# A change to a kernel

A Trainium2 kernel in Tile for eight cores. Each change is traced through the code before it is run; then its result is given, and at the end why.

## The inputs

From the reference program:

~~~python
kernel_name = 'mk_flamingo_gated_d1_seqx_r2_df3764'
~~~

The reference program's inputs, by name, type and shape, before any split over the cores:

~~~text
x: bfloat16 [16, 256, 512]
ctx_1024: bfloat16 [16, 256, 512]
g_xattn: bfloat16 [1]
g_ffn: bfloat16 [1]
L0_xattn_Wq: bfloat16 [512, 512]
L0_xattn_Wkv: bfloat16 [512, 1024]
L0_ffn_gate_w: bfloat16 [512, 8]
L0_ffn_gate_b: bfloat16 [8]
L0_ffn_w1: bfloat16 [8, 512, 512]
L0_ffn_b1: bfloat16 [8, 512]
L0_ffn_w2: bfloat16 [8, 512, 512]
L0_ffn_b2: bfloat16 [8, 512]
L0_ffn_w3: bfloat16 [8, 512, 512]
L0_ffn_b3: bfloat16 [8, 512]
~~~

## The kernel

This version passes the check below.

~~~python
from contextlib import ExitStack
from concourse import mybir
import concourse.bass as bass
from concourse.masks import make_identity
F32 = mybir.dt.float32
I32 = mybir.dt.int32
BF = mybir.dt.bfloat16
FH = mybir.dt.float16
AF = mybir.ActivationFunctionType
OP = mybir.AluOpType
AX = mybir.AxisListType
ET = mybir.EngineType
E = 8
SL = 56
BLK = 5 * SL
NCOL = 288
NG = 2
DC = 16 * SL
ALL = [list(range(8))]
def input_shard_spec():
    r = ("core_a", "core_b", "hbm")
    return {"x": (r, None, None), "ctx_1024": (r, None, None)}
def kernel(tc, ins, outs):
    nc = tc.nc
    out = outs[0][:].flatten_outer_dims()
    x = ins["x"][:].flatten_outer_dims()
    ctx = ins["ctx_1024"][:].flatten_outer_dims()
    scale = 512 ** -0.5
    with ExitStack() as st:
        cst = st.enter_context(tc.tile_pool(name="cst", bufs=1))
        sm = st.enter_context(tc.tile_pool(name="sm", bufs=4))
        ps = st.enter_context(tc.tile_pool(name="ps", bufs=1, space=bass.MemoryType.PSUM))
        def T(shape, dt, name):
            return cst.tile(shape, dt, name=name)
        def pmm(name="mm"):
            return ps.tile([128, 512], F32, tag="mm", name=name, bufs=5)
        def ptp(shape, dt):
            return ps.tile(shape, dt, tag="tp", name="tp", bufs=3)
        xs = T([128, 4, 512], BF, "xs")
        cs = T([128, 4, 512], BF, "cs")
        wq = T([128, 4, 512], BF, "wq")
        wkv = T([128, 4, 1024], BF, "wkv")
        gw = T([128, 4, 8], BF, "gw")
        g2 = T([128, 2], BF, "g2")
        brow = T([12, 128], BF, "brow")
        wkvd = ins["L0_xattn_Wkv"][:].rearrange("(c p) d -> p c d", p=128)
        def rows(t, b):
            return t[256 * b : 256 * b + 256, :].rearrange("(c p) d -> p c d", p=128)
        nc.sync.dma_start(out=cs[:, 0:2, :], in_=rows(ctx, 0))
        nc.scalar.dma_start(out=xs[:, 0:2, :], in_=rows(x, 0))
        nc.sync.dma_start(out=wkv[:, :, 0:512], in_=wkvd[:, :, 0:512])
        nc.scalar.dma_start(out=wq[:], in_=ins["L0_xattn_Wq"][:].rearrange("(c p) d -> p c d", p=128))
        nc.sync.dma_start(out=wkv[:, :, 512:1024], in_=wkvd[:, :, 512:1024])
        nc.sync.dma_start(out=xs[:, 2:4, :], in_=rows(x, 1))
        nc.sync.dma_start(out=cs[:, 2:4, :], in_=rows(ctx, 1))
        for i, n in enumerate(("g_xattn", "g_ffn")):
            nc.sync.dma_start(out=g2[:, i : i + 1], in_=ins[n][:].unsqueeze(0).to_broadcast([128, 1]))
        nc.sync.dma_start(out=gw[:], in_=ins["L0_ffn_gate_w"][:].rearrange("(c p) e -> p c e", p=128))
        pid = nc.sync.partition_id()
        for i, n in enumerate(("L0_ffn_b1", "L0_ffn_b2", "L0_ffn_b3")):
            nc.sync.dma_start(out=brow[4 * i : 4 * i + 4, :], in_=ins[n][:][bass.ds(pid, 1), :].rearrange("e (c p) -> (e c) p", p=128))
        W = {}
        for l in (1, 2, 3):
            W[l] = T([128, 4, 512], BF, f"w{l}")
            nc.sync.dma_start(out=W[l][:], in_=ins[f"L0_ffn_w{l}"][:][bass.ds(pid, 1), :, :].rearrange("e (c p) d -> p (e c) d", p=128))
        idf = T([128, 128], F32, "idf")
        idb = T([128, 128], BF, "idb")
        idh = T([128, 128], FH, "idh")
        make_identity(nc, idf[:])
        nc.vector.tensor_copy(out=idb[:], in_=idf[:])
        nc.vector.tensor_copy(out=idh[:], in_=idf[:])
        mhalf = T([128, 1], F32, "mhalf")
        nc.vector.memset(mhalf[:], -0.5)
        ones = T([128, 128], FH, "ones")
        half = T([128, 128], BF, "half")
        nc.vector.memset(ones[:], 1.0)
        nc.vector.memset(half[:], 0.5)
        upper = T([128, 128], BF, "upper")
        nc.gpsimd.affine_select(out=upper[:], in_=ones[:], pattern=[[1, 128]], compare_op=OP.is_gt, fill=0.0, base=0, channel_multiplier=-1)
        iota = T([128, SL], FH, "iota")
        nc.gpsimd.iota(iota[:], pattern=[[1, SL]], base=-1024, channel_multiplier=0, allow_small_or_imprecise_dtypes=True)
        tg = T([128, 2], F32, "tg")
        nc.scalar.activation(out=tg[:], in_=g2[:], func=AF.Tanh)
        dense, send, recv, every = [], [], [], []
        for b in range(2):
            dense.append(T([128, 5, DC], BF, f"dense{b}"))
            send.append(T([128, 8, 2, 5, SL], BF, f"send{b}"))
            recv.append(T([128, 8, 2, 5, SL], BF, f"recv{b}"))
            every.append(T([128, 8, 2, 512], BF, f"every{b}"))
            nc.gpsimd.memset(dense[b][:], 0.0)
        cnts = [T([128, 2, 8], I32, f"cnts{b}") for b in range(2)]
        rcnt = [T([128, 8, 2], I32, f"rcnt{b}") for b in range(2)]
        one16 = T([1, 16], F32, "one16")
        nc.vector.memset(one16[:], 1.0)
        indp = T([128, 4, 32], BF, "indp")
        nc.gpsimd.memset(indp[:], 0.0)
        indT = T([128, 128], BF, "indT")
        indall = T([128, 8, 128], BF, "indall")
        vacc = T([128, 4, 2 * NG], F32, "vacc")
        vown = T([128, 4], F32, "vown")
        vall = T([128, 8, 4], F32, "vall")
        vrep = T([128, 4, 4, 32], F32, "vrep")
        nc.gpsimd.memset(vrep[:], 0.0)
        bias = T([128, 3, 4], F32, "bias")
        nb3 = T([128, 4], F32, "nb3")
        h = T([128, 4, 512], FH, "h")
        hT = T([128, 4, 512], FH, "hT")
        cT = T([128, 4, 512], BF, "cT")
        qT = T([128, 4, 512], FH, "qT")
        kT = T([128, 4, 512], FH, "kT")
        v = T([128, 4, 512], FH, "v")
        P = T([128, 4, 256], FH, "P")
        PT = T([128, 2, 2, 256], FH, "PT")
        x1b = T([128, 4, 512], BF, "x1b")
        h2 = T([128, 4, 512], FH, "h2")
        h2T = T([128, 4, 512], FH, "h2T")
        ind = T([128, 4, 8], BF, "ind")
        cc = st.enter_context(tc.collective(
            replica_groups=ALL, sems=8, stream="all",
            shared_outs=[t[:] for t in (*recv, *every, *rcnt, indall, vall)]))
        def bcast(i, dst, src, **pat):
            inc = cc.remote_dma_broadcast_einops(dst, src, remote_sem=cc.sems[i], **pat)
            cc.wait_inc(cc.sems[i], inc, acquire=[dst])
        def layernorm(src, dst):
            st6 = sm.tile([128, 6], F32, tag="st6", name="st6")
            mv = sm.tile([128, 2], F32, tag="mv", name="mv")
            rs = sm.tile([128, 1], F32, tag="rs", name="rs")
            nc.vector.bn_stats(out=st6[:], in_=src)
            nc.vector.bn_aggr(out=mv[:], in_=st6[:])
            nc.vector.tensor_scalar(out=rs[:], in0=mv[:, 1:2], scalar1=1e-5, scalar2=None, op0=OP.add)
            nc.gpsimd.tensor_tensor(out=rs[:], in0=rs[:], in1=mhalf[:], op=OP.pow)
            nc.vector.tensor_scalar(out=dst, in0=src, scalar1=mv[:, 0:1], scalar2=rs[:], op0=OP.subtract, op1=OP.mult)
        def transpose4(src, dst, c, ident, dt, copy):
            pt = ptp([128, 4, 128], dt)
            for k in range(4):
                nc.tensor.transpose(pt[:, k, :], src[:, c, 128 * k : 128 * k + 128], ident[:])
            copy(out=dst[:, :, 128 * c : 128 * c + 128], in_=pt[:])
        def project(w, w0, src, dst, b, copy):
            for o2 in range(2):
                p = pmm()
                for j in range(2):
                    o = w0 + 128 * (2 * o2 + j)
                    for k in range(4):
                        nc.tensor.matmul(p[:, 256 * j : 256 * j + 256], lhsT=w[:, k, o : o + 128], rhs=src[:, k, 256 * b : 256 * b + 256], start=(k == 0), stop=(k == 3))
                copy(out=dst[:, 2 * o2 : 2 * o2 + 2, 256 * b : 256 * b + 256], in_=p[:].rearrange("p (j t) -> p j t", j=2))
        def attention(b):
            for c in (2 * b, 2 * b + 1):
                transpose4(cs, cT, c, idb, BF, nc.scalar.copy)
                layernorm(xs[:, c, :], h[:, c, :])
            project(wkv, 0, cT, kT, b, nc.scalar.copy)
            for c in (2 * b, 2 * b + 1):
                transpose4(h, hT, c, idh, FH, nc.vector.tensor_copy)
            project(wq, 0, hT, qT, b, nc.vector.tensor_copy)
            p = pmm("sc")
            nmx = sm.tile([128, 2], F32, tag="nmx", name="nmx")
            rsum = sm.tile([128, 2], F32, tag="rsum", name="rsum")
            for j in range(2):
                q = 2 * b + j
                for o in range(4):
                    nc.tensor.matmul(p[:, 256 * j : 256 * j + 256], lhsT=qT[:, o, 128 * q : 128 * q + 128], rhs=kT[:, o, 256 * b : 256 * b + 256], start=(o == 0), stop=(o == 3))
            nc.vector.reduce_max(out=nmx[:], in_=p[:].rearrange("p (j k) -> p j k", j=2), axis=AX.X)
            nc.vector.tensor_scalar_mul(out=nmx[:], in0=nmx[:], scalar1=-scale)
            for j in range(2):
                nc.scalar.activation(out=P[:, 2 * b + j, :], in_=p[:, 256 * j : 256 * j + 256], func=AF.Exp, bias=nmx[:, j : j + 1], scale=scale, accum_out=rsum[:, j : j + 1])
            for c in (2 * b, 2 * b + 1):
                pv = pmm("pv")
                for k in range(4):
                    nc.tensor.matmul(pv[:], lhsT=cT[:, k, 128 * c : 128 * c + 128], rhs=wkv[:, k, 512:1024], start=(k == 0), stop=(k == 3))
                nc.scalar.copy(out=v[:, c, :], in_=pv[:])
            nc.vector.reciprocal(out=rsum[:], in_=rsum[:])
            nc.vector.tensor_scalar_mul(out=rsum[:], in0=rsum[:], scalar1=tg[:, 0:1])
            pt = ptp([128, 2, 2, 128], FH)
            for k in range(2):
                for j in range(2):
                    nc.tensor.transpose(pt[:, k, j, :], P[:, 2 * b + j, 128 * k : 128 * k + 128], idh[:])
            nc.vector.tensor_copy(out=PT[:, b], in_=pt[:].rearrange("p k j q -> p k (j q)"))
            for j in range(2):
                q = 2 * b + j
                pa = pmm("pa")
                for k in range(2):
                    nc.tensor.matmul(pa[:], lhsT=PT[:, b, k, 128 * j : 128 * j + 128], rhs=v[:, 2 * b + k, :], start=(k == 0), stop=(k == 1))
                x1f = sm.tile([128, 512], F32, tag="x1f", name="x1f", bufs=2)
                nc.vector.scalar_tensor_tensor(out=x1f[:], in0=pa[:], scalar=rsum[:, j : j + 1], in1=xs[:, q, :], op0=OP.mult, op1=OP.add)
                nc.scalar.copy(out=x1b[:, q, :], in_=x1f[:])
                layernorm(x1f[:], h2[:, q, :])
        def gate(b):
            for c in (2 * b, 2 * b + 1):
                transpose4(h2, h2T, c, idh, FH, nc.scalar.copy)
            lg = pmm("lg")
            for k in range(4):
                nc.tensor.matmul(lg[0:8, 0:256], lhsT=gw[:, k, :], rhs=h2T[:, k, 256 * b : 256 * b + 256], start=(k == 0), stop=(k == 3))
            lmx = sm.tile([8, 1], F32, tag="lmx", name="lmx")
            ls = sm.tile([8, 1], F32, tag="ls", name="ls")
            pr = sm.tile([8, 256], F32, tag="pr", name="pr", bufs=2)
            nc.vector.reduce_max(out=lmx[:], in_=lg[0:8, 0:256], axis=AX.X)
            nc.vector.tensor_scalar_mul(out=lmx[:], in0=lmx[:], scalar1=-1.0)
            nc.scalar.activation(out=pr[:], in_=lg[0:8, 0:256], func=AF.Exp, bias=lmx[:], scale=1.0, accum_out=ls[:])
            nc.vector.reciprocal(out=ls[:], in_=ls[:])
            nc.vector.tensor_scalar_mul(out=pr[:], in0=pr[:], scalar1=ls[:])
            pp = ptp([128, 2, 8], F32)
            for j in range(2):
                nc.tensor.transpose(pp[:, j, :], pr[:, 128 * j : 128 * j + 128], idf[0:8, 0:8])
            prt = sm.tile([128, 2, 8], F32, tag="prt", name="prt")
            nc.vector.tensor_copy(out=prt[:], in_=pp[:])
            m8 = sm.tile([128, 2, 8], F32, tag="m8", name="m8")
            for j in range(2):
                nc.vector.max(out=m8[:, j, :], in_=prt[:, j, :])
            ib = ind[:, 2 * b : 2 * b + 2, :]
            nc.vector.tensor_tensor(out=ib, in0=prt[:], in1=m8[:, :, 1:2].to_broadcast([128, 2, 8]), op=OP.is_ge)
            wtok = sm.tile([128, 2, 8], FH, tag="wtok", name="wtok")
            nc.vector.tensor_tensor(out=wtok[:], in0=prt[:], in1=ib, op=OP.mult)
            nc.gpsimd.tensor_copy(out=indp[:, 2 * b : 2 * b + 2, 0:8], in_=ib)
            pc = ptp([128, 2, 2, 8], F32)
            nc.tensor.matmul(pc[:, 0], lhsT=upper[:], rhs=ib, start=True, stop=True)
            nc.tensor.matmul(pc[:, 1], lhsT=half[:], rhs=ib, start=True, stop=True)
            nc.vector.tensor_scalar(out=cnts[b][:], in0=pc[:, 1], scalar1=SL / 2, scalar2=0.25, op0=OP.min, op1=OP.add)
            pos = sm.tile([128, 2, 8], FH, tag="pos", name="pos")
            nc.vector.scalar_tensor_tensor(out=pos[:], in0=ib, scalar=-1024.0, in1=pc[:, 0], op0=OP.mult, op1=OP.add)
            bcast(b, rcnt[b][:], cnts[b][:], rearrange="R p c S -> S p R c")
            for j in range(2):
                c = 2 * b + j
                S = sm.tile([128, 8, SL], FH, tag="S", name="S", bufs=2)
                WS = sm.tile([128, 8, SL], FH, tag="WS", name="WS", bufs=2)
                nc.vector.tensor_tensor(out=S[:], in0=iota[:].unsqueeze(1).to_broadcast([128, 8, SL]), in1=pos[:, j, :].unsqueeze(2).to_broadcast([128, 8, SL]), op=OP.is_equal)
                nc.gpsimd.tensor_tensor(out=WS[:], in0=S[:], in1=wtok[:, j, :].unsqueeze(2).to_broadcast([128, 8, SL]), op=OP.mult)
                for k in range(5):
                    p = pmm("sel")
                    if k < 4:
                        nc.tensor.matmul(p[:, 0 : 8 * SL], lhsT=h2[:, c, 128 * k : 128 * k + 128], rhs=S[:], start=True, stop=True)
                    else:
                        nc.tensor.matmul(p[:, 0 : 8 * SL], lhsT=ones[:], rhs=WS[:], start=True, stop=True)
                    (nc.scalar.copy if k % 2 else nc.vector.tensor_copy)(out=send[b][:, :, j, k, :], in_=p[:, 0 : 8 * SL].rearrange("p (e s) -> p e s", e=8))
            fl = lambda t: t[:].rearrange("p r c k s -> p r (c k s)")
            bcast(2 + b, fl(recv[b]), fl(send[b]), rearrange="R p S f -> S p R f")
        def compact(b):
            inc = sm.tile([1, 16], F32, tag="inc", name="inc")
            off = sm.tile([1, 16], I32, tag="off", name="off")
            rc = rcnt[b][0:1].rearrange("p r c -> p (r c)")
            nc.vector.tensor_tensor_scan(out=inc[:], data0=one16[:], data1=rc, initial=0.0, op0=OP.mult, op1=OP.add)
            nc.vector.tensor_tensor(out=inc[:], in0=inc[:], in1=rc, op=OP.subtract)
            nc.vector.tensor_scalar_mul(out=off[:], in0=inc[:], scalar1=2.0)
            _, offs = nc.values_load_multi_w_load_instructions(off[:], engines=[ET.DVE], min_val=0, max_val=DC - SL, skip_runtime_bounds_check_because="a sum of at most 15 counts, each clipped to SL")
            for i in range(16):
                nc.vector.tensor_copy(out=dense[b][:, :, bass.ds(offs[i], SL)], in_=recv[b][:, i // 2, i % 2])
        def experts(b):
            d = dense[b]
            h1 = [sm.tile([128, 4, NG * NCOL], BF, tag=f"h{l}", name=f"h{l}", bufs=2) for l in range(2)]
            wsum = sm.tile([128, 1], F32, tag="wsum", name="wsum")
            for l in range(2):
                src = (d, h1[0])[l]
                for g in range(NG):
                    for o in range(4):
                        p = pmm("ff")
                        for k in range(4):
                            nc.tensor.matmul(p[:, 0:NCOL], lhsT=W[l + 1][:, k, 128 * o : 128 * o + 128], rhs=src[:, k, NCOL * g : NCOL * g + NCOL], start=(k == 0), stop=(k == 3))
                        nc.scalar.activation(out=h1[l][:, o, NCOL * g : NCOL * g + NCOL], in_=p[:, 0:NCOL], func=AF.Relu, bias=bias[:, l, o : o + 1], scale=1.0)
            for g in range(NG):
                for o in range(4):
                    p = pmm("ff")
                    for k in range(4):
                        nc.tensor.matmul(p[:, 0:NCOL], lhsT=W[3][:, k, 128 * o : 128 * o + 128], rhs=h1[1][:, k, NCOL * g : NCOL * g + NCOL], start=(k == 0), stop=(k == 3))
                    junk = sm.tile([128, NCOL], BF, tag="junk", name="junk")
                    nc.vector.scalar_tensor_tensor(out=junk[:], in0=p[:, 0:NCOL], scalar=nb3[:, o : o + 1], in1=d[:, 4, NCOL * g : NCOL * g + NCOL], op0=OP.max, op1=OP.mult, accum_out=vacc[:, o, NG * b + g : NG * b + g + 1])
            nc.vector.reduce_sum(out=wsum[:], in_=d[:, 4, 0 : NG * NCOL], axis=AX.X)
            return wsum
        attention(0)
        bT = ptp([128, 12], BF)
        nc.tensor.transpose(bT[:], brow[:], idb[0:12, 0:12])
        nc.scalar.copy(out=bias[:].rearrange("p l c -> p (l c)"), in_=bT[:])
        nc.scalar.mul(out=nb3[:], in_=bT[:, 8:12], mul=-1.0)
        gate(0)
        attention(1)
        compact(0)
        gate(1)
        pit = ptp([128, 128], BF)
        nc.tensor.transpose(pit[:], indp[:].rearrange("p c e -> p (c e)"), idb[:])
        nc.scalar.copy(out=indT[:], in_=pit[:])
        bcast(4, indall[:], indT[:], repeat="R p f -> S p R f")
        for b in range(2):
            bcast(5 + b, every[b][:].rearrange("p r c d -> p r (c d)"), x1b[:, 2 * b : 2 * b + 2, :].rearrange("p c d -> p (c d)"), repeat="R p f -> S p R f")
        ws0 = experts(0)
        compact(1)
        ws1 = experts(1)
        wst = sm.tile([128, 1], F32, tag="wst", name="wst")
        nc.vector.tensor_add(out=wst[:], in0=ws0[:], in1=ws1[:])
        nc.vector.reduce_sum(out=vown[:], in_=vacc[:], axis=AX.X)
        nc.vector.scalar_tensor_tensor(out=vown[:], in0=bias[:, 2, :], scalar=wst[:], in1=vown[:], op0=OP.mult, op1=OP.add)
        bcast(7, vall[:], vown[:], repeat="R p f -> S p R f")
        nc.vector.tensor_copy(out=vrep[:, :, :, 0:8], in_=vall[:].rearrange("p e o -> p o e").unsqueeze(2).to_broadcast([128, 4, 4, 8]))
        vp = pmm("vp")
        for o in range(4):
            nc.tensor.transpose(vp[:, 128 * o : 128 * o + 128], vrep[:, o].rearrange("p g e -> p (g e)"), idf[:])
        vb = T([128, 512], BF, "vb")
        nc.vector.tensor_scalar_mul(out=vb[:], in0=vp[:], scalar1=tg[:, 1:2])
        for r in range(8):
            for c in range(4):
                i = 4 * r + c
                po = pmm("po")
                ob = sm.tile([128, 512], BF, tag="ob", name="ob", bufs=6)
                xr = every[c // 2][:, r, c % 2, :]
                nc.tensor.matmul(po[:], lhsT=indall[32 * c : 32 * c + 32, r, :], rhs=vb[32 * c : 32 * c + 32, :], start=True, stop=(i % 2 == 0))
                if i % 2 == 0:
                    nc.vector.tensor_tensor(out=ob[:], in0=po[:], in1=xr, op=OP.add)
                else:
                    nc.tensor.matmul(po[:], lhsT=idb[:], rhs=xr, start=False, stop=True)
                    nc.scalar.copy(out=ob[:], in_=po[:])
                t0 = 512 * r + 128 * c
                nc.sync.dma_start(out=out[t0 : t0 + 128, :], in_=ob[:])
~~~

## The check

Each version is built for the chip and then run in the instruction-level simulator with its race detector on. The run must end, and the outputs must be finite and agree with the reference within bounds. A version can fail by a data race, a semaphore race, a deadlock, NaN or inf, wrong values, a read of memory that it has not written, or a refusal by the build. The simulator fills memory that was never written with NaN and refuses most reads of bytes that still belong to an earlier tile. Tile gives a tile its slot at its first write; tiles of one tag take their slots in the order in which the code first writes them, while other ready work may be reordered; a deadlock over slots is found when the kernel is built.

## Change 1, to the kernel above

~~~diff
--- before.py
+++ after.py
@@ -13,9 +13,8 @@
 E = 8
 SL = 56
 BLK = 5 * SL
-NCOL = 288
-NG = 2
-DC = 16 * SL
+NCOL = 296
+DC = 8 * SL
 ALL = [list(range(8))]
 def input_shard_spec():
     r = ("core_a", "core_b", "hbm")
@@ -33,9 +32,9 @@
         def T(shape, dt, name):
             return cst.tile(shape, dt, name=name)
         def pmm(name="mm"):
-            return ps.tile([128, 512], F32, tag="mm", name=name, bufs=5)
+            return ps.tile([128, 512], F32, tag="mm", name=name, bufs=6)
         def ptp(shape, dt):
-            return ps.tile(shape, dt, tag="tp", name="tp", bufs=3)
+            return ps.tile(shape, dt, tag="tp", name="tp", bufs=2)
         xs = T([128, 4, 512], BF, "xs")
         cs = T([128, 4, 512], BF, "cs")
         wq = T([128, 4, 512], BF, "wq")
@@ -50,11 +49,11 @@
         nc.scalar.dma_start(out=xs[:, 0:2, :], in_=rows(x, 0))
         nc.sync.dma_start(out=wkv[:, :, 0:512], in_=wkvd[:, :, 0:512])
         nc.scalar.dma_start(out=wq[:], in_=ins["L0_xattn_Wq"][:].rearrange("(c p) d -> p c d", p=128))
-        nc.sync.dma_start(out=wkv[:, :, 512:1024], in_=wkvd[:, :, 512:1024])
-        nc.sync.dma_start(out=xs[:, 2:4, :], in_=rows(x, 1))
         nc.sync.dma_start(out=cs[:, 2:4, :], in_=rows(ctx, 1))
         for i, n in enumerate(("g_xattn", "g_ffn")):
-            nc.sync.dma_start(out=g2[:, i : i + 1], in_=ins[n][:].unsqueeze(0).to_broadcast([128, 1]))
+            nc.scalar.dma_start(out=g2[:, i : i + 1], in_=ins[n][:].unsqueeze(0).to_broadcast([128, 1]))
+        nc.sync.dma_start(out=xs[:, 2:4, :], in_=rows(x, 1))
+        nc.sync.dma_start(out=wkv[:, :, 512:1024], in_=wkvd[:, :, 512:1024])
         nc.sync.dma_start(out=gw[:], in_=ins["L0_ffn_gate_w"][:].rearrange("(c p) e -> p c e", p=128))
         pid = nc.sync.partition_id()
         for i, n in enumerate(("L0_ffn_b1", "L0_ffn_b2", "L0_ffn_b3")):
@@ -69,8 +68,6 @@
         make_identity(nc, idf[:])
         nc.vector.tensor_copy(out=idb[:], in_=idf[:])
         nc.vector.tensor_copy(out=idh[:], in_=idf[:])
-        mhalf = T([128, 1], F32, "mhalf")
-        nc.vector.memset(mhalf[:], -0.5)
         ones = T([128, 128], FH, "ones")
         half = T([128, 128], BF, "half")
         nc.vector.memset(ones[:], 1.0)
@@ -80,27 +77,32 @@
         iota = T([128, SL], FH, "iota")
         nc.gpsimd.iota(iota[:], pattern=[[1, SL]], base=-1024, channel_multiplier=0, allow_small_or_imprecise_dtypes=True)
         tg = T([128, 2], F32, "tg")
-        nc.scalar.activation(out=tg[:], in_=g2[:], func=AF.Tanh)
+        tgm = T([128, 4], F32, "tgm")
+        nc.vector.memset(tgm[:], 0.0)
+        m8 = [T([128, 2, 8], F32, f"m8{b}") for b in range(2)]
         dense, send, recv, every = [], [], [], []
         for b in range(2):
-            dense.append(T([128, 5, DC], BF, f"dense{b}"))
             send.append(T([128, 8, 2, 5, SL], BF, f"send{b}"))
             recv.append(T([128, 8, 2, 5, SL], BF, f"recv{b}"))
             every.append(T([128, 8, 2, 512], BF, f"every{b}"))
-            nc.gpsimd.memset(dense[b][:], 0.0)
+            dense.append([T([128, 5, DC], BF, f"dense{b}{j}") for j in range(2)])
         cnts = [T([128, 2, 8], I32, f"cnts{b}") for b in range(2)]
         rcnt = [T([128, 8, 2], I32, f"rcnt{b}") for b in range(2)]
-        one16 = T([1, 16], F32, "one16")
-        nc.vector.memset(one16[:], 1.0)
+        one8 = T([1, 8], F32, "one8")
+        nc.vector.memset(one8[:], 1.0)
         indp = T([128, 4, 32], BF, "indp")
+        vrep = T([128, 4, 4, 32], F32, "vrep")
         nc.gpsimd.memset(indp[:], 0.0)
+        nc.gpsimd.memset(vrep[:], 0.0)
+        for b in range(2):
+            for j in range(2):
+                nc.gpsimd.memset(dense[b][j][:, :, 0:NCOL], 0.0)
         indT = T([128, 128], BF, "indT")
         indall = T([128, 8, 128], BF, "indall")
-        vacc = T([128, 4, 2 * NG], F32, "vacc")
+        vacc = T([128, 4, 4], F32, "vacc")
         vown = T([128, 4], F32, "vown")
         vall = T([128, 8, 4], F32, "vall")
-        vrep = T([128, 4, 4, 32], F32, "vrep")
-        nc.gpsimd.memset(vrep[:], 0.0)
+        wsum = T([128, 4], F32, "wsum")
         bias = T([128, 3, 4], F32, "bias")
         nb3 = T([128, 4], F32, "nb3")
         h = T([128, 4, 512], FH, "h")
@@ -111,198 +113,300 @@
         v = T([128, 4, 512], FH, "v")
         P = T([128, 4, 256], FH, "P")
         PT = T([128, 2, 2, 256], FH, "PT")
+        dg = T([128, 4, 128], FH, "dg")
         x1b = T([128, 4, 512], BF, "x1b")
         h2 = T([128, 4, 512], FH, "h2")
         h2T = T([128, 4, 512], FH, "h2T")
         ind = T([128, 4, 8], BF, "ind")
+        wtok = T([128, 4, 8], FH, "wtok")
+        st.enter_context(tc.manual_schedule(engines={ET.PE, ET.Activation, ET.DVE, ET.Pool}))
         cc = st.enter_context(tc.collective(
             replica_groups=ALL, sems=8, stream="all",
             shared_outs=[t[:] for t in (*recv, *every, *rcnt, indall, vall)]))
         def bcast(i, dst, src, **pat):
             inc = cc.remote_dma_broadcast_einops(dst, src, remote_sem=cc.sems[i], **pat)
             cc.wait_inc(cc.sems[i], inc, acquire=[dst])
-        def layernorm(src, dst):
-            st6 = sm.tile([128, 6], F32, tag="st6", name="st6")
-            mv = sm.tile([128, 2], F32, tag="mv", name="mv")
-            rs = sm.tile([128, 1], F32, tag="rs", name="rs")
-            nc.vector.bn_stats(out=st6[:], in_=src)
-            nc.vector.bn_aggr(out=mv[:], in_=st6[:])
-            nc.vector.tensor_scalar(out=rs[:], in0=mv[:, 1:2], scalar1=1e-5, scalar2=None, op0=OP.add)
-            nc.gpsimd.tensor_tensor(out=rs[:], in0=rs[:], in1=mhalf[:], op=OP.pow)
-            nc.vector.tensor_scalar(out=dst, in0=src, scalar1=mv[:, 0:1], scalar2=rs[:], op0=OP.subtract, op1=OP.mult)
+        def mmgroup(out, pairs):
+            for i, (l, r) in enumerate(pairs):
+                nc.tensor.matmul(out, lhsT=l, rhs=r, start=(i == 0), stop=(i == len(pairs) - 1))
+        def stats(srcs, name):
+            st6 = sm.tile([128, 2, 6], F32, tag="st6", name="st6")
+            mv = sm.tile([128, 2, 2], F32, tag="mv", name="mv")
+            rs = sm.tile([128, 2], F32, tag="rs", name="rs")
+            for j in range(2):
+                nc.vector.bn_stats(out=st6[:, j, :], in_=srcs[j])
+                nc.vector.bn_aggr(out=mv[:, j, :], in_=st6[:, j, :])
+            nc.vector.tensor_scalar(out=rs[:], in0=mv[:, :, 1], scalar1=1e-5, scalar2=-0.5, op0=OP.add, op1=OP.pow)
+            return mv, rs
+        def normalize(dst, src, mv, rs, j):
+            nc.vector.tensor_scalar(out=dst, in0=src, scalar1=mv[:, j, 0:1], scalar2=rs[:, j : j + 1], op0=OP.subtract, op1=OP.mult)
         def transpose4(src, dst, c, ident, dt, copy):
             pt = ptp([128, 4, 128], dt)
             for k in range(4):
                 nc.tensor.transpose(pt[:, k, :], src[:, c, 128 * k : 128 * k + 128], ident[:])
             copy(out=dst[:, :, 128 * c : 128 * c + 128], in_=pt[:])
-        def project(w, w0, src, dst, b, copy):
+        def trC(c):
+            transpose4(cs, cT, c, idb, BF, nc.scalar.copy)
+        def ln1(b):
+            mv, rs = stats([xs[:, 2 * b + j, :] for j in range(2)], "l")
+            for j in range(2):
+                normalize(h[:, 2 * b + j, :], xs[:, 2 * b + j, :], mv, rs, j)
+        def trH(c):
+            transpose4(h, hT, c, idh, FH, nc.vector.tensor_copy)
+        def proj(w, src, dst, b, o2, copy):
+            p = pmm()
+            for j in range(2):
+                o = 128 * (2 * o2 + j)
+                mmgroup(p[:, 256 * j : 256 * j + 256], [(w[:, k, o : o + 128], src[:, k, 256 * b : 256 * b + 256]) for k in range(4)])
+            copy(out=dst[:, 2 * o2 : 2 * o2 + 2, 256 * b : 256 * b + 256], in_=p[:].rearrange("p (j t) -> p j t", j=2))
+        def K(b):
             for o2 in range(2):
-                p = pmm()
-                for j in range(2):
-                    o = w0 + 128 * (2 * o2 + j)
-                    for k in range(4):
-                        nc.tensor.matmul(p[:, 256 * j : 256 * j + 256], lhsT=w[:, k, o : o + 128], rhs=src[:, k, 256 * b : 256 * b + 256], start=(k == 0), stop=(k == 3))
-                copy(out=dst[:, 2 * o2 : 2 * o2 + 2, 256 * b : 256 * b + 256], in_=p[:].rearrange("p (j t) -> p j t", j=2))
-        def attention(b):
-            for c in (2 * b, 2 * b + 1):
-                transpose4(cs, cT, c, idb, BF, nc.scalar.copy)
-                layernorm(xs[:, c, :], h[:, c, :])
-            project(wkv, 0, cT, kT, b, nc.scalar.copy)
-            for c in (2 * b, 2 * b + 1):
-                transpose4(h, hT, c, idh, FH, nc.vector.tensor_copy)
-            project(wq, 0, hT, qT, b, nc.vector.tensor_copy)
+                proj(wkv, cT, kT, b, o2, nc.scalar.copy)
+        def Q(b):
+            proj(wq, hT, qT, b, 0, nc.vector.tensor_copy)
+            proj(wq, hT, qT, b, 1, nc.scalar.copy)
+        def SC(b):
             p = pmm("sc")
             nmx = sm.tile([128, 2], F32, tag="nmx", name="nmx")
             rsum = sm.tile([128, 2], F32, tag="rsum", name="rsum")
             for j in range(2):
                 q = 2 * b + j
-                for o in range(4):
-                    nc.tensor.matmul(p[:, 256 * j : 256 * j + 256], lhsT=qT[:, o, 128 * q : 128 * q + 128], rhs=kT[:, o, 256 * b : 256 * b + 256], start=(o == 0), stop=(o == 3))
+                mmgroup(p[:, 256 * j : 256 * j + 256], [(qT[:, o, 128 * q : 128 * q + 128], kT[:, o, 256 * b : 256 * b + 256]) for o in range(4)])
             nc.vector.reduce_max(out=nmx[:], in_=p[:].rearrange("p (j k) -> p j k", j=2), axis=AX.X)
             nc.vector.tensor_scalar_mul(out=nmx[:], in0=nmx[:], scalar1=-scale)
             for j in range(2):
                 nc.scalar.activation(out=P[:, 2 * b + j, :], in_=p[:, 256 * j : 256 * j + 256], func=AF.Exp, bias=nmx[:, j : j + 1], scale=scale, accum_out=rsum[:, j : j + 1])
-            for c in (2 * b, 2 * b + 1):
-                pv = pmm("pv")
-                for k in range(4):
-                    nc.tensor.matmul(pv[:], lhsT=cT[:, k, 128 * c : 128 * c + 128], rhs=wkv[:, k, 512:1024], start=(k == 0), stop=(k == 3))
-                nc.scalar.copy(out=v[:, c, :], in_=pv[:])
             nc.vector.reciprocal(out=rsum[:], in_=rsum[:])
-            nc.vector.tensor_scalar_mul(out=rsum[:], in0=rsum[:], scalar1=tg[:, 0:1])
-            pt = ptp([128, 2, 2, 128], FH)
+            for j in range(2):
+                nc.vector.tensor_scalar(out=dg[:, 2 * b + j, :], in0=idh[:], scalar1=rsum[:, j : j + 1], scalar2=tg[:, 0:1], op0=OP.mult, op1=OP.mult)
+        def V(c):
+            p = pmm("pv")
+            mmgroup(p[:], [(cT[:, k, 128 * c : 128 * c + 128], wkv[:, k, 512:1024]) for k in range(4)])
+            nc.scalar.copy(out=v[:, c, :], in_=p[:])
+        def PTr(b):
+            pt = ptp([128, 2, 2, 128], F32)
             for k in range(2):
                 for j in range(2):
-                    nc.tensor.transpose(pt[:, k, j, :], P[:, 2 * b + j, 128 * k : 128 * k + 128], idh[:])
-            nc.vector.tensor_copy(out=PT[:, b], in_=pt[:].rearrange("p k j q -> p k (j q)"))
+                    nc.tensor.matmul(pt[:, k, j, :], lhsT=P[:, 2 * b + j, 128 * k : 128 * k + 128], rhs=dg[:, 2 * b + j, :], start=True, stop=True)
+            nc.scalar.copy(out=PT[:, b, 0], in_=pt[:, 0].rearrange("p j q -> p (j q)"))
+            nc.vector.tensor_copy(out=PT[:, b, 1], in_=pt[:, 1].rearrange("p j q -> p (j q)"))
+        def PV(b):
+            pas = []
             for j in range(2):
                 q = 2 * b + j
                 pa = pmm("pa")
-                for k in range(2):
-                    nc.tensor.matmul(pa[:], lhsT=PT[:, b, k, 128 * j : 128 * j + 128], rhs=v[:, 2 * b + k, :], start=(k == 0), stop=(k == 1))
-                x1f = sm.tile([128, 512], F32, tag="x1f", name="x1f", bufs=2)
-                nc.vector.scalar_tensor_tensor(out=x1f[:], in0=pa[:], scalar=rsum[:, j : j + 1], in1=xs[:, q, :], op0=OP.mult, op1=OP.add)
-                nc.scalar.copy(out=x1b[:, q, :], in_=x1f[:])
-                layernorm(x1f[:], h2[:, q, :])
-        def gate(b):
-            for c in (2 * b, 2 * b + 1):
-                transpose4(h2, h2T, c, idh, FH, nc.scalar.copy)
+                mmgroup(pa[:], [(idb[:], xs[:, q, :])] + [(PT[:, b, k, 128 * j : 128 * j + 128], v[:, 2 * b + k, :]) for k in range(2)])
+                pas.append(pa)
+            return pas
+        def ln2(b, pas):
+            mv, rs = stats([p[:] for p in pas], "m")
+            nm = sm.tile([128, 1], F32, tag="nm", name="nm")
+            nc.vector.tensor_scalar(out=nm[:], in0=mv[:, 1, 0:1], scalar1=rs[:, 1:2], scalar2=-1.0, op0=OP.mult, op1=OP.mult)
+            normalize(h2[:, 2 * b, :], pas[0][:], mv, rs, 0)
+            nc.scalar.activation(out=h2[:, 2 * b + 1, :], in_=pas[1][:], func=AF.Identity, bias=nm[:], scale=rs[:, 1:2])
+        def x1copy(b, pas):
+            for j in range(2):
+                nc.scalar.copy(out=x1b[:, 2 * b + j, :], in_=pas[j][:])
+        def trH2(b):
+            transpose4(h2, h2T, 2 * b, idh, FH, nc.scalar.copy)
+            transpose4(h2, h2T, 2 * b + 1, idh, FH, nc.vector.tensor_copy)
+        def LG(b):
             lg = pmm("lg")
-            for k in range(4):
-                nc.tensor.matmul(lg[0:8, 0:256], lhsT=gw[:, k, :], rhs=h2T[:, k, 256 * b : 256 * b + 256], start=(k == 0), stop=(k == 3))
+            mmgroup(lg[0:8, 0:256], [(gw[:, k, :], h2T[:, k, 256 * b : 256 * b + 256]) for k in range(4)])
             lmx = sm.tile([8, 1], F32, tag="lmx", name="lmx")
             ls = sm.tile([8, 1], F32, tag="ls", name="ls")
             pr = sm.tile([8, 256], F32, tag="pr", name="pr", bufs=2)
-            nc.vector.reduce_max(out=lmx[:], in_=lg[0:8, 0:256], axis=AX.X)
-            nc.vector.tensor_scalar_mul(out=lmx[:], in0=lmx[:], scalar1=-1.0)
+            d8 = sm.tile([8, 8], F32, tag="d8", name="d8")
+            nc.vector.reduce_max(out=lmx[:], in_=lg[0:8, 0:256], axis=AX.X, negate=True)
             nc.scalar.activation(out=pr[:], in_=lg[0:8, 0:256], func=AF.Exp, bias=lmx[:], scale=1.0, accum_out=ls[:])
             nc.vector.reciprocal(out=ls[:], in_=ls[:])
-            nc.vector.tensor_scalar_mul(out=pr[:], in0=pr[:], scalar1=ls[:])
+            nc.vector.tensor_scalar_mul(out=d8[:], in0=idf[0:8, 0:8], scalar1=ls[:])
+            return pr, d8
+        def PR(b, pr, d8):
             pp = ptp([128, 2, 8], F32)
             for j in range(2):
-                nc.tensor.transpose(pp[:, j, :], pr[:, 128 * j : 128 * j + 128], idf[0:8, 0:8])
+                nc.tensor.matmul(pp[:, j, :], lhsT=pr[:, 128 * j : 128 * j + 128], rhs=d8[:], start=True, stop=True)
             prt = sm.tile([128, 2, 8], F32, tag="prt", name="prt")
+            sel = sm.tile([128, 2, 8], F32, tag="selm", name="selm")
             nc.vector.tensor_copy(out=prt[:], in_=pp[:])
-            m8 = sm.tile([128, 2, 8], F32, tag="m8", name="m8")
-            for j in range(2):
-                nc.vector.max(out=m8[:, j, :], in_=prt[:, j, :])
+            for j in range(2):
+                nc.vector.max(out=m8[b][:, j, :], in_=prt[:, j, :])
+            nc.vector.memset(m8[b][:, :, 2:8], -1.0)
+            for j in range(2):
+                nc.vector.match_replace(out=sel[:, j, :], in_to_replace=m8[b][:, j, :], in_values=prt[:, j, :], imm_value=-2.0)
             ib = ind[:, 2 * b : 2 * b + 2, :]
-            nc.vector.tensor_tensor(out=ib, in0=prt[:], in1=m8[:, :, 1:2].to_broadcast([128, 2, 8]), op=OP.is_ge)
-            wtok = sm.tile([128, 2, 8], FH, tag="wtok", name="wtok")
-            nc.vector.tensor_tensor(out=wtok[:], in0=prt[:], in1=ib, op=OP.mult)
+            nc.vector.tensor_scalar(out=ib, in0=sel[:], scalar1=-1.5, scalar2=None, op0=OP.is_lt)
+            nc.vector.tensor_tensor(out=wtok[:, 2 * b : 2 * b + 2, :], in0=prt[:], in1=ib, op=OP.mult)
             nc.gpsimd.tensor_copy(out=indp[:, 2 * b : 2 * b + 2, 0:8], in_=ib)
+        def POS(b):
+            ib = ind[:, 2 * b : 2 * b + 2, :]
             pc = ptp([128, 2, 2, 8], F32)
             nc.tensor.matmul(pc[:, 0], lhsT=upper[:], rhs=ib, start=True, stop=True)
             nc.tensor.matmul(pc[:, 1], lhsT=half[:], rhs=ib, start=True, stop=True)
-            nc.vector.tensor_scalar(out=cnts[b][:], in0=pc[:, 1], scalar1=SL / 2, scalar2=0.25, op0=OP.min, op1=OP.add)
             pos = sm.tile([128, 2, 8], FH, tag="pos", name="pos")
             nc.vector.scalar_tensor_tensor(out=pos[:], in0=ib, scalar=-1024.0, in1=pc[:, 0], op0=OP.mult, op1=OP.add)
+            Ss = []
+            for j in range(2):
+                S = sm.tile([128, 8, SL], FH, tag="S", name="S", bufs=2)
+                nc.vector.tensor_tensor(out=S[:], in0=iota[:].unsqueeze(1).to_broadcast([128, 8, SL]), in1=pos[:, j, :].unsqueeze(2).to_broadcast([128, 8, SL]), op=OP.is_equal)
+                Ss.append(S)
+                if j == 0:
+                    nc.vector.tensor_scalar(out=cnts[b][:], in0=pc[:, 1], scalar1=SL / 2, scalar2=0.25, op0=OP.min, op1=OP.add)
             bcast(b, rcnt[b][:], cnts[b][:], rearrange="R p c S -> S p R c")
-            for j in range(2):
-                c = 2 * b + j
-                S = sm.tile([128, 8, SL], FH, tag="S", name="S", bufs=2)
-                WS = sm.tile([128, 8, SL], FH, tag="WS", name="WS", bufs=2)
-                nc.vector.tensor_tensor(out=S[:], in0=iota[:].unsqueeze(1).to_broadcast([128, 8, SL]), in1=pos[:, j, :].unsqueeze(2).to_broadcast([128, 8, SL]), op=OP.is_equal)
-                nc.gpsimd.tensor_tensor(out=WS[:], in0=S[:], in1=wtok[:, j, :].unsqueeze(2).to_broadcast([128, 8, SL]), op=OP.mult)
-                for k in range(5):
-                    p = pmm("sel")
-                    if k < 4:
-                        nc.tensor.matmul(p[:, 0 : 8 * SL], lhsT=h2[:, c, 128 * k : 128 * k + 128], rhs=S[:], start=True, stop=True)
-                    else:
-                        nc.tensor.matmul(p[:, 0 : 8 * SL], lhsT=ones[:], rhs=WS[:], start=True, stop=True)
-                    (nc.scalar.copy if k % 2 else nc.vector.tensor_copy)(out=send[b][:, :, j, k, :], in_=p[:, 0 : 8 * SL].rearrange("p (e s) -> p e s", e=8))
+            return Ss
+        def SEL(b, j, S):
+            c = 2 * b + j
+            for k in range(5):
+                p = pmm("sel")
+                if k < 4:
+                    nc.tensor.matmul(p[:, 0 : 8 * SL], lhsT=h2[:, c, 128 * k : 128 * k + 128], rhs=S[:], start=True, stop=True)
+                else:
+                    for e in range(8):
+                        nc.tensor.matmul(p[:, SL * e : SL * e + SL], lhsT=wtok[:, c, e : e + 1].to_broadcast([128, 128]), rhs=S[:, e, :], start=True, stop=True)
+                (nc.vector.tensor_copy if k % 2 else nc.scalar.copy)(out=send[b][:, :, j, k, :], in_=p[:, 0 : 8 * SL].rearrange("p (e s) -> p e s", e=8))
+        def SEND(b):
             fl = lambda t: t[:].rearrange("p r c k s -> p r (c k s)")
             bcast(2 + b, fl(recv[b]), fl(send[b]), rearrange="R p S f -> S p R f")
-        def compact(b):
-            inc = sm.tile([1, 16], F32, tag="inc", name="inc")
-            off = sm.tile([1, 16], I32, tag="off", name="off")
-            rc = rcnt[b][0:1].rearrange("p r c -> p (r c)")
-            nc.vector.tensor_tensor_scan(out=inc[:], data0=one16[:], data1=rc, initial=0.0, op0=OP.mult, op1=OP.add)
-            nc.vector.tensor_tensor(out=inc[:], in0=inc[:], in1=rc, op=OP.subtract)
-            nc.vector.tensor_scalar_mul(out=off[:], in0=inc[:], scalar1=2.0)
-            _, offs = nc.values_load_multi_w_load_instructions(off[:], engines=[ET.DVE], min_val=0, max_val=DC - SL, skip_runtime_bounds_check_because="a sum of at most 15 counts, each clipped to SL")
-            for i in range(16):
-                nc.vector.tensor_copy(out=dense[b][:, :, bass.ds(offs[i], SL)], in_=recv[b][:, i // 2, i % 2])
+        def X1(b):
+            bcast(5 + b, every[b][:].rearrange("p r c d -> p r (c d)"), x1b[:, 2 * b : 2 * b + 2, :].rearrange("p c d -> p (c d)"), repeat="R p f -> S p R f")
+        def offsets(b):
+            offs = []
+            for j in range(2):
+                inc = sm.tile([1, 8], F32, tag="inc", name="inc")
+                off = sm.tile([1, 8], I32, tag="off", name="off")
+                rc = rcnt[b][0:1, :, j]
+                nc.vector.tensor_tensor_scan(out=inc[:], data0=one8[:], data1=rc, initial=0.0, op0=OP.mult, op1=OP.add)
+                nc.vector.memset(off[:, 0:1], 0)
+                nc.vector.tensor_scalar_mul(out=off[:, 1:8], in0=inc[:, 0:7], scalar1=2.0)
+                offs.append(off)
+            return offs
+        def compact(b, j, off):
+            eng, et = ((nc.vector, ET.DVE), (nc.gpsimd, ET.Pool))[j]
+            _, rg = nc.values_load_multi_w_load_instructions(off[:], engines=[et], min_val=0, max_val=DC - SL, skip_runtime_bounds_check_because="a sum of at most 7 counts, each clipped to SL")
+            for r in range(8):
+                dst = dense[b][j][:, :, 0:SL] if r == 0 else dense[b][j][:, :, bass.ds(rg[r], SL)]
+                eng.tensor_copy(out=dst, in_=recv[b][:, r, j])
+        def layer(l, src, dst, g):
+            for o in range(4):
+                p = pmm("ff")
+                mmgroup(p[:, 0:NCOL], [(W[l + 1][:, k, 128 * o : 128 * o + 128], src[:, k, 0:NCOL]) for k in range(4)])
+                nc.scalar.activation(out=dst[:, o, :], in_=p[:, 0:NCOL], func=AF.Relu, bias=bias[:, l, o : o + 1], scale=1.0)
+        def layer3(src, w, g):
+            for o in range(4):
+                p = pmm("ff")
+                mmgroup(p[:, 0:NCOL], [(W[3][:, k, 128 * o : 128 * o + 128], src[:, k, 0:NCOL]) for k in range(4)])
+                junk = sm.tile([128, NCOL], BF, tag="junk", name="junk")
+                nc.vector.scalar_tensor_tensor(out=junk[:], in0=p[:, 0:NCOL], scalar=nb3[:, o : o + 1], in1=w, op0=OP.max, op1=OP.mult, accum_out=vacc[:, o, g : g + 1])
         def experts(b):
-            d = dense[b]
-            h1 = [sm.tile([128, 4, NG * NCOL], BF, tag=f"h{l}", name=f"h{l}", bufs=2) for l in range(2)]
-            wsum = sm.tile([128, 1], F32, tag="wsum", name="wsum")
-            for l in range(2):
-                src = (d, h1[0])[l]
-                for g in range(NG):
-                    for o in range(4):
-                        p = pmm("ff")
-                        for k in range(4):
-                            nc.tensor.matmul(p[:, 0:NCOL], lhsT=W[l + 1][:, k, 128 * o : 128 * o + 128], rhs=src[:, k, NCOL * g : NCOL * g + NCOL], start=(k == 0), stop=(k == 3))
-                        nc.scalar.activation(out=h1[l][:, o, NCOL * g : NCOL * g + NCOL], in_=p[:, 0:NCOL], func=AF.Relu, bias=bias[:, l, o : o + 1], scale=1.0)
-            for g in range(NG):
-                for o in range(4):
-                    p = pmm("ff")
-                    for k in range(4):
-                        nc.tensor.matmul(p[:, 0:NCOL], lhsT=W[3][:, k, 128 * o : 128 * o + 128], rhs=h1[1][:, k, NCOL * g : NCOL * g + NCOL], start=(k == 0), stop=(k == 3))
-                    junk = sm.tile([128, NCOL], BF, tag="junk", name="junk")
-                    nc.vector.scalar_tensor_tensor(out=junk[:], in0=p[:, 0:NCOL], scalar=nb3[:, o : o + 1], in1=d[:, 4, NCOL * g : NCOL * g + NCOL], op0=OP.max, op1=OP.mult, accum_out=vacc[:, o, NG * b + g : NG * b + g + 1])
-            nc.vector.reduce_sum(out=wsum[:], in_=d[:, 4, 0 : NG * NCOL], axis=AX.X)
-            return wsum
-        attention(0)
+            hs = [[sm.tile([128, 4, NCOL], BF, tag=f"h{l}{j}", name=f"h{l}{j}", bufs=2) for j in range(2)] for l in range(2)]
+            for j in range(2):
+                layer(0, dense[b][j], hs[0][j], j)
+            for j in range(2):
+                layer(1, hs[0][j], hs[1][j], j)
+            for j in range(2):
+                layer3(hs[1][j], dense[b][j][:, 4, 0:NCOL], 2 * b + j)
+                nc.vector.reduce_sum(out=wsum[:, 2 * b + j : 2 * b + j + 1], in_=dense[b][j][:, 4, 0:NCOL], axis=AX.X)
+        nc.scalar.activation(out=tg[:], in_=g2[:], func=AF.Tanh)
+        trC(0)
+        trC(1)
+        ln1(0)
+        K(0)
+        trH(0)
+        trH(1)
+        Q(0)
+        trC(2)
+        trC(3)
+        ln1(1)
+        SC(0)
+        V(0)
+        V(1)
+        K(1)
+        PTr(0)
+        trH(2)
+        trH(3)
+        pa0 = PV(0)
+        ln2(0, pa0)
+        Q(1)
+        x1copy(0, pa0)
+        SC(1)
+        trH2(0)
+        V(2)
+        lg0 = LG(0)
+        V(3)
         bT = ptp([128, 12], BF)
         nc.tensor.transpose(bT[:], brow[:], idb[0:12, 0:12])
         nc.scalar.copy(out=bias[:].rearrange("p l c -> p (l c)"), in_=bT[:])
         nc.scalar.mul(out=nb3[:], in_=bT[:, 8:12], mul=-1.0)
-        gate(0)
-        attention(1)
-        compact(0)
-        gate(1)
+        PR(0, *lg0)
+        PTr(1)
+        S0 = POS(0)
+        pa1 = PV(1)
+        SEL(0, 0, S0[0])
+        ln2(1, pa1)
+        SEL(0, 1, S0[1])
+        SEND(0)
+        x1copy(1, pa1)
+        X1(0)
+        trH2(1)
+        lg1 = LG(1)
+        PR(1, *lg1)
+        S1 = POS(1)
+        off0 = offsets(0)
+        compact(0, 1, off0[1])
+        SEL(1, 0, S1[0])
+        SEL(1, 1, S1[1])
+        SEND(1)
+        compact(0, 0, off0[0])
         pit = ptp([128, 128], BF)
         nc.tensor.transpose(pit[:], indp[:].rearrange("p c e -> p (c e)"), idb[:])
         nc.scalar.copy(out=indT[:], in_=pit[:])
         bcast(4, indall[:], indT[:], repeat="R p f -> S p R f")
-        for b in range(2):
-            bcast(5 + b, every[b][:].rearrange("p r c d -> p r (c d)"), x1b[:, 2 * b : 2 * b + 2, :].rearrange("p c d -> p (c d)"), repeat="R p f -> S p R f")
-        ws0 = experts(0)
-        compact(1)
-        ws1 = experts(1)
+        X1(1)
+        experts(0)
+        off1 = offsets(1)
+        compact(1, 1, off1[1])
+        compact(1, 0, off1[0])
+        experts(1)
+        for c in range(4):
+            nc.vector.tensor_copy(out=tgm[32 * c : 32 * c + 32, c : c + 1], in_=tg[32 * c : 32 * c + 32, 1:2])
         wst = sm.tile([128, 1], F32, tag="wst", name="wst")
-        nc.vector.tensor_add(out=wst[:], in0=ws0[:], in1=ws1[:])
+        nc.vector.reduce_sum(out=wst[:], in_=wsum[:], axis=AX.X)
         nc.vector.reduce_sum(out=vown[:], in_=vacc[:], axis=AX.X)
         nc.vector.scalar_tensor_tensor(out=vown[:], in0=bias[:, 2, :], scalar=wst[:], in1=vown[:], op0=OP.mult, op1=OP.add)
         bcast(7, vall[:], vown[:], repeat="R p f -> S p R f")
+        def xr(i):
+            c, r = divmod(i, 8)
+            return every[c // 2][:, r, c % 2, :]
+        def start(i):
+            po = pmm("po")
+            nc.tensor.matmul(po[:], lhsT=idb[:], rhs=xr(i), start=True, stop=False)
+            return po
+        onact = [i % 2 == 1 or i in (10, 20) for i in range(32)]
+        ahead = {}
+        for i in (1, 3, 5, 7):
+            ahead[i] = start(i)
         nc.vector.tensor_copy(out=vrep[:, :, :, 0:8], in_=vall[:].rearrange("p e o -> p o e").unsqueeze(2).to_broadcast([128, 4, 4, 8]))
-        vp = pmm("vp")
+        vp = ps.tile([128, 512], F32, tag="tp", name="vp", bufs=2)
         for o in range(4):
             nc.tensor.transpose(vp[:, 128 * o : 128 * o + 128], vrep[:, o].rearrange("p g e -> p (g e)"), idf[:])
-        vb = T([128, 512], BF, "vb")
-        nc.vector.tensor_scalar_mul(out=vb[:], in0=vp[:], scalar1=tg[:, 1:2])
-        for r in range(8):
-            for c in range(4):
-                i = 4 * r + c
+        vb = T([128, 4, 512], BF, "vb")
+        for c in range(4):
+            if c % 2 == 0:
+                nc.vector.tensor_scalar_mul(out=vb[:, c, :], in0=vp[:], scalar1=tgm[:, c : c + 1])
+            else:
+                nc.scalar.activation(out=vb[:, c, :], in_=vp[:], func=AF.Copy, scale=tgm[:, c : c + 1])
+        for i in range(32):
+            c, r = divmod(i, 8)
+            if i % 2 == 0:
+                ob = sm.tile([128, 2, 512], BF, tag="ob", name="ob", bufs=6)
+            if onact[i]:
+                po = ahead.pop(i) if i in ahead else start(i)
+                nc.tensor.matmul(po[:], lhsT=indall[:, r, :], rhs=vb[:, c, :], start=False, stop=True)
+                nc.scalar.copy(out=ob[:, i % 2, :], in_=po[:])
+            else:
                 po = pmm("po")
-                ob = sm.tile([128, 512], BF, tag="ob", name="ob", bufs=6)
-                xr = every[c // 2][:, r, c % 2, :]
-                nc.tensor.matmul(po[:], lhsT=indall[32 * c : 32 * c + 32, r, :], rhs=vb[32 * c : 32 * c + 32, :], start=True, stop=(i % 2 == 0))
-                if i % 2 == 0:
-                    nc.vector.tensor_tensor(out=ob[:], in0=po[:], in1=xr, op=OP.add)
-                else:
-                    nc.tensor.matmul(po[:], lhsT=idb[:], rhs=xr, start=False, stop=True)
-                    nc.scalar.copy(out=ob[:], in_=po[:])
-                t0 = 512 * r + 128 * c
-                nc.sync.dma_start(out=out[t0 : t0 + 128, :], in_=ob[:])
+                nc.tensor.matmul(po[:], lhsT=indall[:, r, :], rhs=vb[:, c, :], start=True, stop=True)
+                nc.vector.tensor_tensor(out=ob[:, i % 2, :], in0=po[:], in1=xr(i), op=OP.add)
+            if i % 2:
+                dst = out.rearrange("(r c p) d -> p r c d", r=8, c=4)[:, r - 1 : r + 1, c, :]
+                nc.sync.dma_start(out=dst, in_=ob[:])
~~~

### Trace

1. The diff, in order.
- Constants: `NCOL` 288 to 296, `NG` dropped, `DC` 896 to 448.
- PSUM tags: `mm` 5 to 6 banks, `tp` 3 to 2.
- Loads reordered; `g2` moves to the scalar queue.
- `mhalf` and `one16` go; `tgm`, cst `m8`, `one8`, `dg`, `wtok` and `wsum` come.
- `dense[b]` becomes two tiles, zeroed only in `0:NCOL`.
- `manual_schedule` now covers PE, Activation, DVE and Pool.
- Attention, gate, selection, compaction and experts are split into pieces.
- The tail gets a 4 x 512 `vb`, `ahead`, and a two-row `ob`.

2. PSUM. `mm` takes 6 and `tp` 2, which is 8 banks of 2 KiB. The largest `tp` tiles, `[128, 2, 2, 128]` F32 and `vp`, are 2048 bytes each, one bank. The count is exact and fits.

3. Do the long-held banks lock? `pa1` holds two `mm` slots from `PV(1)` to `x1copy(1)`, with ten `sel` tiles between. Slots come from a free pool, so four remain for `sel`, and each is released by its own copy. A strict rotation would have put the fifth `sel` tile on `pa1`'s first slot, but Tile allocates from what is free. `ahead` holds four (1, 3, 5, 7); i=0 takes a fifth, and i=1 finishes a held one. No cycle results. `S` has 2 slots: `POS(1)` writes its pair after `SEL(0, 1)` on PE has been written in the code, so those wait on earlier work only.

4. Accumulation bits. In `SEL` with k=4, eight `start=True, stop=True` matmuls write disjoint 56-column ranges. The Trainium skill (PSUM) says `first_mm` clears bits and not data, and none of the eight accumulates later. In `PV`, the `idb` matmul starts and two more add. The `proj` halves run one after the other. Closed.

5. Compaction with real numbers. `off[0]`=0 and `off[r]`=2·inc[r-1]; each count is at most 28, so the last offset is at most 7·56=392=`DC - SL`, and 392+56=448 stays in bounds. Columns past 296 may be unwritten, but `src[:, k, 0:NCOL]` and `dense[b][j][:, 4, 0:NCOL]` stop at 296. The average chunk holds 8·32=256 columns plus rounding, so 296 leaves about 36; an overflow would drop only a few tokens. j=1 runs on Pool, SBUF to SBUF, and Tile makes the overlapping writes of `dense[b][j]` wait in the order of the code, so overlapping copies stay ordered.

6. Gate. `max` gives the top eight, the memset makes entries 2 to 7 equal to -1, and the probabilities are never negative, so only two entries become -2; `is_lt` -1.5 selects exactly those. `d8` scales by 1/sum inside the F32 matmul: 8 rows contracted, output `[128, 8]`. Right.

7. LayerNorm 2. `nm` = -mean·rs, then Identity gives x·rs - mean·rs. `bn_stats` reads one PSUM input, which VectorE may do. `dg` carries rsum·tg, so `PT` is already scaled; the residual arrives through `idb`. Consistent.

8. Tail. `tgm[:, c]` is tg in rows 32c to 32c+31 and 0 elsewhere, so contracting all 128 rows of `indall[:, r, :]` leaves chunk c only. `ob[:, 0]` is r-1 and `ob[:, 1]` is r; `dst` takes `r - 1 : r + 1` at the same c. `vacc` and `wsum` have all four columns 2b+j written.

9. Broadcasts. Order is 0, 2, 5, 1, 3, 4, 6, 7, each semaphore used once. Every core issues its send before its wait, and the sources are written earlier in the code. No cross-core cycle is visible.

10. SBUF space, since `ob` doubles and `vb` quadruples. Each tile is padded to 32 bytes per partition. The cst pool:
- `xs`, `cs`, `wq` 12288; `wkv` 8192; `gw` 64; `g2` 32; `brow` 256; W 12288: 33120.
- Identities 1024; `ones`, `half`, `upper` 768; `iota` 128; `tg`, `tgm` 64; `m8` 128: 35232.
- `send` 17920, `recv` 17920, `every` 32768, `dense` 17920: 121760.
- `cnts`, `rcnt` 256; `one8` 32; `indp` 256; `vrep` 2048; `indT` 256; `indall` 2048: 126656.
- `vacc` 64, `vown` 32, `vall` 128, `wsum` 32, `bias` 64, `nb3` 32: 127008.
- `h`, `hT`, `cT`, `qT`, `kT`, `v` 24576; `P`, `PT` 4096; `dg` 1024; `x1b`, `h2`, `h2T` 12288; `ind`, `wtok` 128; `vb` 4096: 173216.

11. The sm pool, slots times padded size:
- `st6` 256, `mv` 128, `rs` 128, `nmx` 128, `rsum` 128, `nm` 128, `lmx` 128, `ls` 128: 1152.
- `pr` 2048, `d8` 128, `prt` 256, `selm` 256, `pos` 128, `S` 1792: 5760.
- `inc` and `off` 256: 6016.
- `h00`, `h01`, `h10`, `h11`: 8 x 2368 = 18944: 24960.
- `junk` 4 x 608 = 2432, `wst` 128: 27520.
- `ob` 6 x 2048 = 12288: 39808.

The sum is 173216 + 39808 = 213024 bytes.

12. Is that above the limit? The Trainium skill (SBUF) gives 224 KiB active less 16 KiB of descriptor scratch, about 208 KiB, which is 212992. The total is 32 bytes over, before any constants the builder keeps itself. The former version sums the same way to 168928 + 39040 = 207968, which fits. Without padding the new total is about 211948, and reserving fewer slots for tags with only one or two tiles would also fit, so the finding rests on full `bufs` slots at 32-byte padding, as the tag rule describes.

13. Operand legality. `tensor_scalar` with `pow`, `reduce_max(negate=True)`, Copy with a per-partition scale and a stride-0 stationary operand are all new forms; the Trainium skill states no ban on them, and the column step 0 lies inside its range for fast weight load.

14. Weighing. Dataflow, bounds, banks and semaphores trace clean. The one fault met is the allocation of SBUF, overshooting by a hair, and it would appear at the build, ahead of any run. The forecast is a refusal for space, held with moderate confidence because the margin is 32 bytes; should the pools fit, the version is expected to pass.

Verdict before the run: the build refuses it (chance of passing: 42 in 100).

### Result

The version was refused by the build.

~~~text
ValueError: Not enough space for pool "sm" with 38.875 kb per partition, max_allocated=0 in MemoryType.SB. There was 38.6875 kb per partition left
Pool allocated at kernel.py:36
~~~

## Trying a fix

Steps 10 to 12 found this. The message's 38.875 kb is the trace's 39808 bytes for "sm"; 38.6875 kb left is 39616, so the shortage is 192 bytes. A repair must free that. `junk` is write-only scratch in default four slots; two release 1216.

~~~diff
--- before.py
+++ after.py
@@ -296,5 +296,5 @@
                 p = pmm("ff")
                 mmgroup(p[:, 0:NCOL], [(W[3][:, k, 128 * o : 128 * o + 128], src[:, k, 0:NCOL]) for k in range(4)])
-                junk = sm.tile([128, NCOL], BF, tag="junk", name="junk")
+                junk = sm.tile([128, NCOL], BF, tag="junk", name="junk", bufs=2)
                 nc.vector.scalar_tensor_tensor(out=junk[:], in0=p[:, 0:NCOL], scalar=nb3[:, o : o + 1], in1=w, op0=OP.max, op1=OP.mult, accum_out=vacc[:, o, g : g + 1])
         def experts(b):
~~~

With two `junk` slots `sm` needs 38592 bytes, 37.6875 kb, against 38.6875 kb left, so it fits with 1024 bytes over. Only DVE writes `junk` and nothing reads it, so no slot cycle arises. The remaining risk is a fault hidden behind the allocation: an operand form refused, space needed after `sm`, the fixed engine order, or tokens past column 296. The trace closes most of these. Chance of passing: 72 in 100.

The patched version stopped with an error in the simulator.

~~~text
concourse.bass_interp.WorkerFailure: Worker process crashed during simulation: 2 (exit code 1), 3 (exit code 1), 4 (exit code 1), 5 (exit code 1), 6 (exit code 1), 7 (exit code 1), 8 (exit code 1)
Worker 2 raised NotImplementedError: DVE TensorScalarPtr wait:S[DVE_88]>=8 out=[dt.float32@rs_219_set:[[2, 128], [1, 2]]] in=[dt.float32@mv_218_set+1:[[4, 128], [2, 2]], 0.00001, -0.5] op0=AluOpType.add reverse0=False op1=AluOpType.pow reverse1=False apply_transpose=False is_tensor_scalar_addr=False is_scalar_tensor_tensor=False is_tensor_tensor_scan=False negate_second_output=False  update:S[DVE_88]++1 layer=timed_kernel: pow has no VectorE implementation on trn2 (neuron-cc rejects it); use GpSimd
(The other workers' errors are in this exception's `raised`, and on stderr.)
~~~

### A second try, on top of the first

The first try's cause was right: the pools now fit, and the run reaches a second fault that the refusal hid. The message names a VectorE instruction writing `rs`, with scalars 0.00001 and -0.5 and operations add and `pow`, and says that `pow` has no VectorE implementation on trn2. That is the `tensor_scalar` in `stats`, which change 1 made by folding the former GpSimd power into the addition and removing `mhalf`. Both `ln1` and `ln2` call it, and no other printed line uses `pow`. Step 13 let the form through. A repair can keep the addition on VectorE and take the power on GpSimd. The kernel before the change passed with `nc.gpsimd.tensor_tensor` and an exponent tile, so that form returns, with `mhalf` two columns wide for the paired statistics.

~~~diff
--- before.py
+++ after.py
@@ -80,4 +80,6 @@
         tgm = T([128, 4], F32, "tgm")
         nc.vector.memset(tgm[:], 0.0)
+        mhalf = T([128, 2], F32, "mhalf")
+        nc.vector.memset(mhalf[:], -0.5)
         m8 = [T([128, 2, 8], F32, f"m8{b}") for b in range(2)]
         dense, send, recv, every = [], [], [], []
@@ -137,5 +139,6 @@
                 nc.vector.bn_stats(out=st6[:, j, :], in_=srcs[j])
                 nc.vector.bn_aggr(out=mv[:, j, :], in_=st6[:, j, :])
-            nc.vector.tensor_scalar(out=rs[:], in0=mv[:, :, 1], scalar1=1e-5, scalar2=-0.5, op0=OP.add, op1=OP.pow)
+            nc.vector.tensor_scalar(out=rs[:], in0=mv[:, :, 1], scalar1=1e-5, scalar2=None, op0=OP.add)
+            nc.gpsimd.tensor_tensor(out=rs[:], in0=rs[:], in1=mhalf[:], op=OP.pow)
             return mv, rs
         def normalize(dst, src, mv, rs, j):
~~~

The power returns to an instruction that passed before, on operands in SBUF. `mhalf` takes 32 of the 1024 spare bytes. Pool's fixed order gains one operation per `stats` call; each waits only on statistics earlier in the code, and the one in `ln2(1)` follows the first count broadcast, so no cycle arises. Forms later in the run, `negate=True`, `match_replace` and the stride-0 stationary operand, remain untested, as do races under the fixed order. Chance of passing: 77 in 100.

The patched version passed the check.

The run confirms both repairs together: the pools fit with two `junk` slots, and the power runs on GpSimd; the `junk` repair alone did not pass, and the patched version was not run on a chip. The patch cures both faults. It gives up two `junk` slots and the fused add and power, so each `stats` call again passes from VectorE to GpSimd and back. Fewer slots for `wst`, a tag with one tile, could also free 96 bytes towards the space.

## Why change 1 failed

The rule that decides the refusal is that a tag reserves all its `bufs` slots, each as large as its largest tile and padded; the size in the message bears this out. The change took `cst` from 168928 to 173216 bytes, through `vb`, `dg` and small tiles. It took `sm` from 39040 to 39808: the doubled `ob` added 6144 and the `h{l}{j}` tags 512, while `x1f` and `WS` left with 5888. Before the change the sum was 5024 bytes under 212992. What remained for `sm` implies 160 bytes beyond the printed `cst` tiles; a likely holder is the builder's own constants.

The second rule comes from the simulator's message: `pow` belongs on GpSimd on trn2, since VectorE has no implementation of it there. Before the change `layernorm` kept to this, with the power in `nc.gpsimd.tensor_tensor` and only the addition on VectorE.

On a chip. The build refuses this version, so no program exists and nothing reaches a chip.

The trace in hindsight. The trace's cause for the refusal was right, reached by steps 10 to 12, and the pool sums for both versions recount correctly.

Step 12's 32 bytes over is right against 212992, and that step set aside the constants that the builder keeps. Step 14's "the margin is 32 bytes" drops that reservation and is false: the shortage is 192. The result settles step 12's doubt about padding and full `bufs` slots.

Step 13 accepted `pow` on VectorE because it had met no ban, and the first patched run refused that form. Step 14's "The one fault met is the allocation of SBUF" therefore missed a second fault, and its expectation that the version would pass once the pools fit did not hold. The patched version keeps the other forms of step 13 and passed. Step 5's "an overflow would drop only a few tokens" was a guess, and no run isolates it.

To carry over. When a change widens or adds tiles in a nearly full SBUF, add up every tag as padded size times `bufs`, for both pools. Do not count on the last few hundred bytes below the limit, because the builder may hold bytes that the kernel does not print; the build's message gives what is really left. When a change moves an operation to another engine, do not take the lack of a known ban as proof that the engine implements it.
